# A change to a kernel

A Trainium2 kernel in raw Bass. Each change is traced through the code before it is run; then its result is given, and at the end why.

## The inputs

The reference program's inputs, by name, type and shape:

~~~text
x: float32 [4, 1024, 256]
ctx_1024: float32 [4, 77, 256]
mask_Bx1xSxS2_bk1: bool [4, 1, 1024, 77]
L0_xattn_wq: float32 [256, 256]
L0_xattn_bq: float32 [256]
L0_xattn_wk: float32 [256, 256]
L0_xattn_bk: float32 [256]
L0_xattn_wv: float32 [256, 256]
L0_xattn_bv: float32 [256]
L0_xattn_wo: float32 [256, 256]
L0_xattn_bo: float32 [256]
L0_ffn_router: float32 [256, 8]
L0_ffn_experts_gate: float32 [8, 256, 128]
L0_ffn_experts_up: float32 [8, 256, 128]
L0_ffn_experts_down: float32 [8, 128, 256]
L0_ffn_shared_gate: float32 [256, 256]
L0_ffn_shared_up: float32 [256, 256]
L0_ffn_shared_down: float32 [256, 256]
~~~

## The kernel

This version passes the check below. Parts that the changes do not touch are left out, as marked.

~~~python
from contextlib import ExitStack
import numpy as np
import concourse.bass as bass
from concourse import mybir
# ... lines 5 to 10 stand in the diff
AX = mybir.AxisListType
B, S, D = 4, 1024, 256
KEYS, HEADS, HD = 77, 16, 16
E, DE, DS = 8, 128, 256
P = 128
C = D // P
HC = HEADS // C
GT = 512
TG = GT // P
NG = B * S // GT
NT = B * S // P
HK = HC * KEYS
NJ = (HK + P - 1) // P
VW = HD + 1
MASKED = -(2.0 ** 120)
EPS = 1e-5
MROW = 96
HC_UNIT = 6
UNITS = [(0, 6), (6, 12), (12, 16)]
TILE_HEADS = [(P * j // KEYS, min(P * (j + 1) - 1, HK - 1) // KEYS - P * j // KEYS + 1) for j in range(NJ)]
NHMAX = max(n for _, n in TILE_HEADS)
def constants():
    f = np.arange(NJ * P)
    head, key = f // KEYS, f % KEYS
    live = f < HK
    sel = np.zeros((P, C, NJ * P), np.float32)
    for c in range(C):
# ... lines 38 to 48 stand in the diff
            "c_ident": np.eye(P, dtype=np.float32)}
def build(nc, a, out, kscr):
    with nc.sbuf_tensor("x_res", [P, NT, D], F32) as x_res, nc.sbuf_tensor("ident", [P, P], F32) as ident:
        attention(nc, a, kscr, x_res, ident)
        feed_forward(nc, a, out, x_res, ident)
def attention(nc, a, kscr, x_res, ident):
    ctx = ExitStack()
    with ctx:
        def sb(name, shape, dt=F32):
            return ctx.enter_context(nc.sbuf_tensor(name, shape, dt))
        def ps(name, shape, dt=F32):
            return ctx.enter_context(nc.psum_tensor(name, shape, dt))
        def sem(name):
# ... lines 62 to 72 stand in the diff
        w_lo = sb("w_lo", [P, 2, C, D], F32R)
        bq = sb("bq", [P, C])
        bk = sb("bk", [P, C])
        bv = sb("bv", [1, D])
        bo = sb("bo", [P, D])
# ... lines 78 to 88 stand in the diff
        mt_raw = sb("mt_raw", [KEYS, NG, GT], U8)
        hold = sb("hold", [P, 1])
        mbias = sb("mbias", [P, 2, TG, KEYS], BF16)
        rhs_mm = sb("rhs_mm", [P, 2, GT], F32R)
        stats = sb("stats", [P, TG, 6])
        mv = sb("mv", [P, TG, 2])
        ve = sb("ve", [P, TG])
# ... lines 96 to 122 stand in the diff
        mask_in = sem("mask_in")
        consts_ready = sem("consts_ready")
# ... lines 125 to 133 stand in the diff
        kb_stored = sem("kb_stored")
        vb_mm = sem("vb_mm")
# ... lines 136 to 176 stand in the diff
        mk_v = a["mask_tok"]
        mt_v = a["mask_key"]
        Q, K, V, O = range(4)
        NCONST = 16 * 4
        NATTN = 16 * (4 + 4 + 1)
        block = ctx.enter_context(nc.Block())
        @block.sync
        def _(sp):
# ... lines 185 to 190 left out
            sp.dma_start(mt_raw[:], mt_v.rearrange("g k t -> k g t")).then_inc(mask_in, 16)
            sp.dma_start(ident[:], a["c_ident"]).then_inc(const_in, 16)
            for i, name in enumerate(("wq", "wk", "wv", "wo")):
                sp.dma_start(w_raw[:, i], a[name].rearrange("(c p) n -> p c n", p=P)).then_inc(wattn_in, 16)
            sp.dma_start(ctx_t[:], a["ctx_t"].rearrange("(c p) n -> p c n", p=P)).then_inc(wattn_in, 16)
            sp.dma_start(bq[:], a["bq"]).then_inc(wattn_in, 16)
            sp.dma_start(bk[:], a["bk"]).then_inc(wattn_in, 16)
# ... lines 198 to 317 stand in the diff
            for g in range(2):
                step(g, g, True, True)
            with act.Fori(2, NG - 3, 2) as r:
                for u in range(2):
                    step(r + u, u, True, True)
            step(NG - 2, 0, True, False)
            step(NG - 1, 1, False, False)
        @block.vector
# ... lines 326 to 332 stand in the diff
                                 MASKED, None, ALU.mult).then_inc(mask_ready, 1)
                v_.tensor_scalar(rhs_mm[0:KEYS, u], mt_raw[:, bass.ds(g, 1)].rearrange("p o k -> p (o k)"),
                                 MASKED, None, ALU.mult).then_inc(mask_ready, 1)
            def nans(g, u):
                v_.tensor_scalar(allmasked[:], mx[:], MASKED / 2, 3e38, ALU.is_le, ALU.mult).then_inc(nan_step, 1)
                dve.wait_ge(nan_step, g + 1)
                v_.tensor_scalar(nanfix[:, u], allmasked[:], 3e38, 0.0, ALU.mult, ALU.mult).then_inc(nan_ready, 1)
            def stats_of(g):
                dve.wait_ge(x_in, (g + 1) * 16)
                for i in range(TG):
                    v_.bn_stats(stats[:, i], x_res[:, bass.ds(g * TG + i, 1), :].rearrange("p o d -> p (o d)")
                                ).then_inc(stat_step, 1)
                dve.wait_ge(stat_step, TG * (g + 1))
                v_.memset(hold[:], 0.0)
                for i in range(TG):
                    v_.bn_aggr(mv[:, i], stats[:, i]).then_inc(aggr_step, 1)
                dve.wait_ge(aggr_step, TG * (g + 1))
# ... lines 350 to 369 stand in the diff
                    h0, h1 = UNITS[k]
                    dve.wait_ge(mx_filled, 3 * TG * g + n + 1)
                    v_.tensor_reduce(mx[:, i, h0:h1],
                                     ps_mx[n % 2][:, 0:(h1 - h0) * KEYS].rearrange("p (h k) -> p h k", k=KEYS),
# ... lines 374 to 390 stand in the diff
                    v_.reciprocal(rden[:, t], den[:, t]).then_inc(rden_step, 1)
                    dve.wait_ge(rden_step, TG * g + t + 1)
                    v_.tensor_tensor(o[:, t].rearrange("p (h d) -> p h d", d=HD), num[:, :, 0:HD],
                                     rden[:, t].unsqueeze(2).to_broadcast([P, HEADS, HD]), ALU.mult).then_inc(o_ready, 1)
            def residual(g, t):
# ... lines 396 to 463 stand in the diff
                step(g, g, True, True)
            with dve.Fori(2, NG - 3, 2) as r:
                for u in range(2):
                    step(r + u, u, True, True)
            step(NG - 2, 0, True, False)
            step(NG - 1, 1, False, False)
# ... lines 470 to 518 stand in the diff
                bank = ps_mx[n % 2]
                mm_(bank[:, 0:(h1 - h0) * KEYS], ident_b[:],
                    mbias[:, u, i].unsqueeze(1).to_broadcast([P, h1 - h0, KEYS]), start=True, stop=True)
                for c in range(C):
                    lo, hi = max(h0, c * HC), min(h1, (c + 1) * HC)
                    if lo < hi:
                        last = mm_(bank[:, (lo - h0) * KEYS:(hi - h0) * KEYS], q_hi[:, u, c, i * P:(i + 1) * P],
                                   kmax[:, c, (lo - c * HC) * KEYS:(hi - c * HC) * KEYS],
                                   start=False, stop=True, skip_group_check=True)
                last.then_inc(mx_filled, 1)
# ... lines 529 to 539 stand in the diff
                rows = min(P, HK - j * P)
                dst = ps_sc[n % 2][0:rows]
                at = slice(j * P, j * P + rows)
                mm_(dst, sel_r[:, c, at], rhs_mm[:, u], start=True, stop=False)
                mm_(dst, kcur[:, 0, c, at], q_hi[:, u, c], start=False, stop=False)
# ... lines 545 to 602 stand in the diff
                        maxima(g + 1, 1 - u, unit)
# ... lines 604 to 622 stand in the diff
                for u in range(2):
                    step(r + u, u, True, True)
            step(NG - 2, 0, True, False)
            step(NG - 1, 1, False, False)
def feed_forward(nc, a, out, x_res, ident):
    ctx = ExitStack()
    with ctx:
        def sb(name, shape, dt=F32):
            return ctx.enter_context(nc.sbuf_tensor(name, shape, dt))
        def ps(name, shape, dt=F32):
            return ctx.enter_context(nc.psum_tensor(name, shape, dt))
        def sem(name):
            return ctx.enter_context(nc.semaphore(name))
        def f32(ap):
            return ap.bitcast(F32)
# ... lines 638 to 654 left out
        xn = sb("xn2", [P, TG, D])
# ... lines 656 to 679 left out
        w_hi_ready = sem("fw_hi_ready")
        w_lo_ready = sem("fw_lo_ready")
        r_parts = sem("r_parts")
        pow_ready = sem("pow_ready")
        stat_step = sem("f_stat_step")
        aggr_step = sem("f_aggr_step")
        stats_ready = sem("f_stats_ready")
        rstd_ready = sem("f_rstd_ready")
        xn_ready = sem("f_xn_ready")
        xt_filled = sem("xt_filled")
# ... lines 690 to 759 left out
            def copy(dst, src):
                return nc.scalar.activation(dst, src, ACT.Copy)
# ... lines 762 to 784 left out
            def step(t, u, first):
                for m in range(NU):
                    n, b = NU * t + m, (NU * u + m) % 2
                    silu(n, b)
                    if not (first and m == 0):
                        hidden(n - 1, 1 - b)
# ... lines 791 to 880 left out
            def step(t, u, first):
                for m in range(NU):
                    n, b = NU * t + m, (NU * u + m) % 2
                    gated(n, b, t, m)
                    if not (first and m == 0):
                        hidden(n - 1, 1 - b)
                    if m == 2 and not first:
                        finish(t - 1, 1 - u)
# ... lines 889 to 898 left out
        def _(pe):
# ... lines 900 to 936 left out
            def hidden(n, b):
# ... lines 938 to 940 left out
                for k in range(2):
                    last = nc.tensor.transpose(ps_ht[b][:, k], hid[:, b, k], ident[:])
                last.then_inc(ht_filled, 1)
            def down(t, u, n, b, m):
# ... lines 945 to 948 left out
                for k in range(2):
                    for x, w in ((ht_hi, dn_hi), (ht_lo, dn_hi), (ht_hi, dn_lo)):
                        last = mm_(ps_y[u][:], x[:, b, k], w[:, 2 * m + k], start=(m == 0 and i == 0),
# ... lines 952 to 982 left out
def kernel(**inputs):
# ... lines 984 to 995 left out
    arrays.update(constants())
    nc = _bacc.Bacc("TRN2", target_bir_lowering=False, num_devices=1)
# ... lines 998 to 1004 stand in the diff
~~~

## The check

Each version is built for the chip and then run in the instruction-level simulator with its race detector on. The run must end, and the outputs must be finite and agree with the reference within bounds. A version can fail by a data race, a semaphore race, a deadlock, NaN or inf, wrong values, a read of memory that it has not written, or a refusal by the build. The simulator fills memory that was never written with NaN and refuses most reads of bytes that still belong to an earlier tile.

## Change 1, to the kernel above

~~~diff
--- before.py
+++ after.py
@@ -5,6 +5,7 @@
 F32 = mybir.dt.float32
 F32R = mybir.dt.float32r
 BF16 = mybir.dt.bfloat16
+F16 = mybir.dt.float16
 U8 = mybir.dt.uint8
 ALU = mybir.AluOpType
 ACT = mybir.ActivationFunctionType
@@ -38,11 +39,11 @@
         sel[key[live], c, f[live]] = 1.0
         sel[MROW + head[live] + c * HC, c, f[live]] = -1.0
         sel[MROW + HEADS + head[live] + c * HC, c, f[live]] = -1.0
-    vmask = np.zeros((P, NJ, NHMAX, VW), np.float32)
+    vmask = np.zeros((P, NJ, NHMAX), np.float32)
     for j, (h0, n) in enumerate(TILE_HEADS):
         for h in range(n):
             rows = f[(f // P == j) & live & (head == h0 + h)]
-            vmask[rows % P, j, h, :] = 1.0
+            vmask[rows % P, j, h] = 1.0
     ksel = np.zeros((P, HC), np.float32)
     ksel[np.arange(P), np.arange(P) // HD] = 1.0 / np.sqrt(HD)
     return {"c_sel": sel.reshape(P, -1), "c_vmask": vmask.reshape(P, -1), "c_ksel": ksel,
@@ -62,11 +63,11 @@
             return ctx.enter_context(nc.semaphore(name))
         def f32(ap):
             return ap.bitcast(F32)
-        ident_r = sb("ident_r", [P, P], F32R)
         ident_b = sb("ident_b", [P, P], BF16)
         sel_raw = sb("sel_raw", [P, C * NJ * P])
         sel_r = sb("sel_r", [P, C, NJ * P], F32R)
-        vmask = sb("vmask", [P, NJ, NHMAX, VW])
+        sel_b = sb("sel_b", [KEYS, C, NJ * P], BF16)
+        vmask = sb("vmask", [P, NJ, NHMAX])
         ksel = sb("ksel", [P, HC])
         w_raw = sb("w_raw", [P, 4, C, D])
         w_hi = sb("w_hi", [P, 2, C, D], F32R)
@@ -78,11 +79,11 @@
         ones1 = sb("ones1", [1, P])
         ctx_t = sb("ctx_t", [P, C, B * KEYS])
         kt = sb("kt", [P, C, B, KEYS])
-        v_sb = sb("v_sb", [KEYS, B, D + HD])
+        v_part = sb("v_part", [KEYS, B, HEADS + 1, 3, VW], BF16)
+        v_rest = sb("v_rest", [KEYS, B, D])
+        vb = sb("vb", [P, B, C, NJ, NHMAX, 3, VW], BF16)
         kb = sb("kb", [P, C, HC, KEYS])
-        kb_hi = sb("kb_hi", [P, C, HK], F32R)
-        kb_lo = sb("kb_lo", [P, C, HK], F32R)
-        vb = sb("vb", [P, B, C, NJ, NHMAX, VW])
+        kb_part = sb("kb_part", [P, 2, C, HK], F32R)
         kcur = sb("kcur", [P, 2, C, HK], F32R)
         kmax = sb("kmax", [P, C, HK], F32R)
         mk_raw = sb("mk_raw", [P, NG, TG * KEYS], U8)
@@ -96,27 +97,26 @@
         rstd = sb("rstd", [P, TG])
         pow_e = sb("pow_e", [P, TG])
         xn = sb("xn", [P, TG, D])
-        xn_hi = sb("xn_hi", [P, TG, D], F32R)
-        xn_lo = sb("xn_lo", [P, TG, D], F32R)
-        xnt = sb("xnt", [P, TG, 2 * C, P], F32R)
+        xnt_hi = sb("xnt_hi", [P, TG, C, P], F32R)
+        xnt_lo = sb("xnt_lo", [P, TG, C, P], F32R)
         q_hi = sb("q_hi", [P, 2, C, GT], F32R)
         q_lo = sb("q_lo", [P, 2, C, GT], F32R)
         mx = sb("mx", [P, TG, HEADS])
-        mm = sb("mm", [P, TG, P], F32R)
-        pt = sb("pt", [P, C * NJ, GT])
+        mm = sb("mm", [P, TG, 2 * HEADS], F32R)
+        pf = sb("pf", [P, 2, GT])
+        p_hi = sb("p_hi", [P, C * NJ, GT], F16)
+        p_lo = sb("p_lo", [P, C * NJ, GT], F16)
         allmasked = sb("allmasked", [P, TG, HEADS])
         nanfix = sb("nanfix", [P, 2, TG, HEADS])
         den = sb("den", [P, TG, HEADS])
         rden = sb("rden", [P, TG, HEADS])
         o = sb("o", [P, TG, D])
-        o_hi = sb("o_hi", [P, TG, D], F32R)
-        o_lo = sb("o_lo", [P, TG, D], F32R)
-        ot = sb("ot", [P, TG, 2 * C, P], F32R)
+        ot_hi = sb("ot_hi", [P, TG, C, P], F32R)
+        ot_lo = sb("ot_lo", [P, TG, C, P], F32R)
         ps_mx = [ps(f"ps_mx{i}", [P, 512]) for i in range(2)]
         ps_sc = [ps(f"ps_sc{i}", [P, GT]) for i in range(2)]
-        ps_t = [ps(f"ps_t{i}", [P, 2 * C, P]) for i in range(2)]
-        ps_q = ps("ps_q", [P, 512])
-        ps_pv = ps("ps_pv", [P, 512])
+        ps_t = [ps(f"ps_t{i}", [P, 2, C, P]) for i in range(2)]
+        ps_q = [ps(f"ps_q{i}", [P, 512]) for i in range(2)]
         const_in = sem("const_in")
         wattn_in = sem("wattn_in")
         x_in = sem("x_in")
@@ -125,9 +125,13 @@
         w_hi_ready = sem("w_hi_ready")
         w_lo_ready = sem("w_lo_ready")
         zeroed = sem("zeroed")
-        prep_mm = sem("prep_mm")
+        kt_mm = sem("kt_mm")
         kt_ready = sem("kt_ready")
-        v_ready = sem("v_ready")
+        v_mm = sem("v_mm")
+        v1_ready = sem("v1_ready")
+        r1_ready = sem("r1_ready")
+        v2_ready = sem("v2_ready")
+        v3_ready = sem("v3_ready")
         kb_raw_done = sem("kb_raw_done")
         kb_hi_done = sem("kb_hi_done")
         kb_lo_done = sem("kb_lo_done")
@@ -136,41 +140,38 @@
         vb_done = sem("vb_done")
         kmax_in = sem("kmax_in")
         kcur_in = sem("kcur_in")
-        nan_step = sem("nan_step")
-        stat_step = sem("stat_step")
-        aggr_step = sem("aggr_step")
-        mx_hi_step = sem("mx_hi_step")
-        den_step = sem("den_step")
-        rden_step = sem("rden_step")
-        prep_act = sem("prep_act")
         mask_ready = sem("mask_ready")
         stats_ready = sem("stats_ready")
         rstd_ready = sem("rstd_ready")
+        stat_step = sem("stat_step")
+        aggr_step = sem("aggr_step")
         xn_ready = sem("xn_ready")
-        xn_hi_ready = sem("xn_hi_ready")
-        xn_lo_ready = sem("xn_lo_ready")
         xb_ready = sem("xb_ready")
-        xnt_filled = sem("xnt_filled")
-        xnt_act = sem("xnt_act")
-        xnt_dve = sem("xnt_dve")
+        xt_filled = sem("xt_filled")
+        xt_hi_ready = sem("xt_hi_ready")
+        xt_lo_ready = sem("xt_lo_ready")
         q_filled = sem("q_filled")
         q_hi_ready = sem("q_hi_ready")
         q_lo_ready = sem("q_lo_ready")
         mx_filled = sem("mx_filled")
         mx_used = sem("mx_used")
+        mx_hi_step = sem("mx_hi_step")
         mm_ready = sem("mm_ready")
         mt_filled = sem("mt_filled")
         mt_ready = sem("mt_ready")
+        nan_step = sem("nan_step")
         nan_ready = sem("nan_ready")
         sc_filled = sem("sc_filled")
-        exp_done = sem("exp_done")
+        p_hi_ready = sem("p_hi_ready")
+        pf_ready = sem("pf_ready")
+        p_lo_ready = sem("p_lo_ready")
         pv_filled = sem("pv_filled")
+        den_step = sem("den_step")
+        rden_step = sem("rden_step")
         o_ready = sem("o_ready")
-        o_hi_ready = sem("o_hi_ready")
-        o_lo_ready = sem("o_lo_ready")
         ot_filled = sem("ot_filled")
-        ot_act = sem("ot_act")
-        ot_dve = sem("ot_dve")
+        ot_hi_ready = sem("ot_hi_ready")
+        ot_lo_ready = sem("ot_lo_ready")
         op_filled = sem("op_filled")
         x1_ready = sem("x1_ready")
         x_v = a["x"].rearrange("b (g p i) d -> (b g) p i d", p=P, i=TG)
@@ -198,120 +199,114 @@
             sp.dma_start(bv[:], a["bv"]).then_inc(wattn_in, 16)
             sp.dma_start(bo[:], a["bo"].to_broadcast([P, D])).then_inc(wattn_in, 16)
             sp.dma_start(sel_raw[:], a["c_sel"]).then_inc(const_in, 16)
-            sp.dma_start(vmask[:].rearrange("p j h v -> p (j h v)"), a["c_vmask"]).then_inc(const_in, 16)
+            sp.dma_start(vmask[:].rearrange("p j h -> p (j h)"), a["c_vmask"]).then_inc(const_in, 16)
             sp.dma_start(ksel[:], a["c_ksel"]).then_inc(const_in, 16)
             for g in range(1, NG):
                 load_x(g)
-            for b in range(B):
-                sp.wait_ge(kb_hi_done, b + 1)
-                sp.dma_start(kscr[b, 0], f32(kb_hi[:])).then_inc(kb_stored, 16)
+            for b in range(1, B):
                 sp.wait_ge(kb_lo_done, b + 1)
-                sp.dma_start(kscr[b, 1], f32(kb_lo[:])).then_inc(kb_stored, 16)
-                sp.wait_ge(kb_stored, 32 * (b + 1))
-            sp.dma_start(f32(kmax[:]), kscr[0, 0]).then_inc(kmax_in, 16)
-            def keys_for_scores(b):
-                sp.dma_start(f32(kcur[:]), kscr[bass.ds(b, 1)].rearrange("o h p c n -> p (o h) c n")).then_inc(kcur_in, 16)
-            def keys_for_maxima(b):
-                sp.dma_start(f32(kmax[:]), kscr[bass.ds(b, 1), 0].rearrange("o p c n -> p (o c) n")).then_inc(kmax_in, 16)
-            sp.dma_start(f32(kcur[:]), kscr[0].rearrange("h p c n -> p h c n")).then_inc(kcur_in, 16)
-            with sp.Fori(0, NG - 3, 2) as r:
-                sp.wait_ge(mx_filled, 3 * TG * (r + 2))
-                keys_for_maxima(r // 2 + 1)
-                sp.wait_ge(sc_filled, C * NJ * (r + 2))
-                keys_for_scores(r // 2 + 1)
+                sp.dma_start(kscr[b], f32(kb_part[:]).rearrange("p h c n -> p (h c n)")).then_inc(kb_stored, 16)
+                if b == 1:
+                    sp.wait_ge(kb_stored, 16)
+                    sp.wait_ge(mx_filled, 3 * TG * 2)
+                    sp.dma_start(f32(kmax[:]).rearrange("p c n -> p (c n)"), kscr[1, :, 0:C * HK]).then_inc(kmax_in, 16)
+            sp.wait_ge(kb_stored, 16 * (B - 1))
+            for b in range(1, B):
+                if b > 1:
+                    sp.wait_ge(mx_filled, 3 * TG * 2 * b)
+                    sp.dma_start(f32(kmax[:]).rearrange("p c n -> p (c n)"), kscr[b, :, 0:C * HK]).then_inc(kmax_in, 16)
+                sp.wait_ge(sc_filled, C * NJ * 2 * b)
+                sp.dma_start(f32(kcur[:]).rearrange("p h c n -> p (h c n)"), kscr[b]).then_inc(kcur_in, 16)
         @block.gpsimd
         def _(pool):
             g_ = nc.gpsimd
             g_.memset(ones1[:], 1.0).then_inc(zeroed, 1)
-            g_.memset(f32(mm[:]), 0.0).then_inc(zeroed, 1)
             g_.memset(pow_e[:], -0.5).then_inc(zeroed, 1)
-            g_.memset(v_sb[:, :, D:], 0.0).then_inc(zeroed, 1)
-            pool.wait_ge(zeroed, 5)
-            pool.wait_ge(wattn_in, NATTN)
+            g_.memset(v_part[:], 0.0).then_inc(zeroed, 1)
+            pool.wait_ge(zeroed, 3)
+            g_.memset(v_part[:, :, 0:HEADS, 0, HD:], 1.0).then_inc(zeroed, 1)
             def norm(g):
                 pool.wait_ge(stats_ready, g + 1)
                 g_.tensor_tensor(rstd[:], ve[:], pow_e[:], ALU.pow).then_inc(rstd_ready, 1)
-            def low(g):
-                pool.wait_ge(xn_hi_ready, g + 1)
-                g_.tensor_tensor(xn_lo[:], xn[:], f32(xn_hi[:]), ALU.subtract).then_inc(xn_lo_ready, 1)
+            def biased(g):
+                pool.wait_ge(xn_ready, g + 1)
                 for i in range(TG):
                     at = x_res[:, bass.ds(g * TG + i, 1), :].rearrange("p o d -> p (o d)")
                     g_.tensor_tensor(at, at, bo[:], ALU.add).then_inc(xb_ready, 1)
-            def o_low(g):
-                for t in range(TG):
-                    pool.wait_ge(o_hi_ready, TG * g + t + 1)
-                    g_.tensor_tensor(o_lo[:, t], o[:, t], f32(o_hi[:, t]), ALU.subtract).then_inc(o_lo_ready, 1)
-            for g in range(2):
+            norm(0)
+            pool.wait_ge(wattn_in, NATTN)
+            biased(0)
+            norm(1)
+            biased(1)
+            norm(2)
+            biased(2)
+            with pool.Fori(3, NG) as g:
                 norm(g)
-                low(g)
-            def step(g, u, scores_next, project_next):
-                if project_next:
-                    norm(g + 2)
-                    low(g + 2)
-                o_low(g)
-            for g in range(2):
-                step(g, g, True, True)
-            with pool.Fori(2, NG - 3, 2) as r:
-                for u in range(2):
-                    step(r + u, u, True, True)
-            step(NG - 2, 0, True, False)
-            step(NG - 1, 1, False, False)
+                biased(g)
         @block.scalar
         def _(act):
             def copy(dst, src):
                 return nc.scalar.activation(dst, src, ACT.Copy)
-            act.wait_ge(const_in, NCONST)
-            copy(ident_r[:], ident[:]).then_inc(consts_ready, 1)
-            copy(ident_b[:], ident[:]).then_inc(consts_ready, 1)
-            copy(sel_r[:].rearrange("p c n -> p (c n)"), sel_raw[:]).then_inc(consts_ready, 1)
             act.wait_ge(wattn_in, NATTN)
             copy(w_hi[:, 0], w_raw[:, Q]).then_inc(w_hi_ready, 1)
             copy(w_hi[:, 1], w_raw[:, O]).then_inc(w_hi_ready, 1)
-            act.wait_ge(zeroed, 5)
-            for b in range(B):
-                act.wait_ge(prep_mm, C + b + 1)
-                copy(v_sb[:, b, 0:D], ps_mx[b % 2][0:KEYS, 0:D]).then_inc(v_ready, 1)
-            def normal_high(g):
-                act.wait_ge(xn_ready, g + 1)
-                act.wait_ge(xnt_filled, TG * g)
-                copy(xn_hi[:], xn[:]).then_inc(xn_hi_ready, 1)
             def project(g, u):
-                for i in (0, 2):
-                    act.wait_ge(xnt_filled, TG * g + i + 1)
+                for k in range(2):
+                    act.wait_ge(xt_filled, 2 * g + k + 1)
                     act.wait_ge(q_filled, C * g)
-                    copy(xnt[:, i], ps_t[0][:]).then_inc(xnt_act, 1)
+                    copy(xnt_hi[:, 2 * k:2 * k + 2], ps_t[k][:]).then_inc(xt_hi_ready, 1)
                 for c in range(C):
                     act.wait_ge(q_filled, C * g + c + 1)
-                    nc.scalar.activation(q_hi[:, u, c], ps_q[:], ACT.Identity, bias=bq[:, c:c + 1]).then_inc(q_hi_ready, 1)
+                    nc.scalar.activation(q_hi[:, u, c], ps_q[c][:], ACT.Identity, bias=bq[:, c:c + 1]).then_inc(q_hi_ready, 1)
+            def keys_high(b):
+                act.wait_ge(kb_raw_done, b + 1)
+                if b >= 2:
+                    act.wait_ge(kb_stored, 16 * (b - 1))
+                dst = kb_part if b else kcur
+                src = kb[:].rearrange("p c h k -> p c (h k)")
+                copy(dst[:, 0], src).then_inc(kb_hi_done, 1)
+                if b == 0:
+                    copy(kmax[:], src).then_inc(kb_hi_done, 1)
             def exps(g, js):
                 for j in js:
                     rows = min(P, HK - (j % NJ) * P)
                     act.wait_ge(sc_filled, C * NJ * g + j + 1)
-                    act.wait_ge(pv_filled, TG * g)
-                    nc.scalar.activation(pt[0:rows, j], ps_sc[j % 2][0:rows], ACT.Exp).then_inc(exp_done, 1)
-            def heads_high(g):
-                for t in range(TG):
-                    act.wait_ge(o_ready, TG * g + t + 1)
-                    copy(o_hi[:, t], o[:, t]).then_inc(o_hi_ready, 1)
+                    if not (isinstance(g, int) and g == 0):
+                        act.wait_ge(pv_filled, TG * g)
+                    nc.scalar.activation(p_hi[0:rows, j], ps_sc[j % 2][0:rows], ACT.Exp).then_inc(p_hi_ready, 1)
+                    if not (isinstance(g, int) and g == 0 and j < 2):
+                        act.wait_ge(p_lo_ready, C * NJ * g + j - 1)
+                    nc.scalar.activation(pf[0:rows, j % 2], ps_sc[j % 2][0:rows], ACT.Exp).then_inc(pf_ready, 1)
             def heads_transposed(g):
-                for t in (0, 2):
-                    act.wait_ge(ot_filled, TG * g + t + 1)
-                    copy(ot[:, t], ps_t[0][:]).then_inc(ot_act, 1)
-            normal_high(0)
+                for k in range(2):
+                    act.wait_ge(ot_filled, 2 * g + k + 1)
+                    copy(ot_hi[:, 2 * k:2 * k + 2], ps_t[k][:]).then_inc(ot_hi_ready, 1)
+            act.wait_ge(const_in, NCONST)
+            copy(ident_b[:], ident[:]).then_inc(consts_ready, 1)
+            keys_high(0)
             project(0, 0)
-            for b in range(B):
-                act.wait_ge(kb_raw_done, b + 1)
-                if b >= 1:
-                    act.wait_ge(kb_stored, 32 * b)
-                copy(kb_hi[:].rearrange("p c n -> p (c n)"), kb[:].rearrange("p c h k -> p (c h k)")).then_inc(kb_hi_done, 1)
-            normal_high(1)
+            copy(sel_b[:].rearrange("p c n -> p (c n)"), sel_raw[0:KEYS]).then_inc(consts_ready, 1)
+            copy(sel_r[:].rearrange("p c n -> p (c n)"), sel_raw[:]).then_inc(consts_ready, 1)
+            act.wait_ge(zeroed, 5)
+            for n in range(2):
+                act.wait_ge(v_mm, n + 1)
+                for k in range(2):
+                    last = copy(v_part[:, 2 * n + k, 0:HEADS, 0, 0:HD],
+                                ps_mx[n][0:KEYS, k * D:(k + 1) * D].rearrange("p (h d) -> p h d", d=HD))
+                last.then_inc(v1_ready, 1)
+            for n in range(2):
+                act.wait_ge(r1_ready, n + 1)
+                for k in range(2):
+                    last = copy(v_part[:, 2 * n + k, 0:HEADS, 1, 0:HD],
+                                v_rest[:, 2 * n + k].rearrange("p (h d) -> p h d", d=HD))
+                last.then_inc(v2_ready, 1)
             project(1, 1)
             def step(g, u, scores_next, project_next):
-                exps(g, range(0, 5))
-                if project_next:
-                    normal_high(g + 2)
-                exps(g, range(5, C * NJ))
-                heads_high(g)
+                exps(g, range(C * NJ))
+                if isinstance(g, int) and g < 2:
+                    keys_high(g + 1)
+                    if g == 1:
+                        keys_high(3)
                 if project_next:
                     project(g + 2, u)
                 heads_transposed(g)
@@ -326,7 +321,7 @@
         def _(dve):
             v_ = nc.vector
             def masks(g, u):
-                if not isinstance(g, int):
+                if not (isinstance(g, int) and g < 2):
                     dve.wait_ge(sc_filled, C * NJ * (g - 1))
                 v_.tensor_scalar(mbias[:, u].rearrange("p i k -> p (i k)"),
                                  mk_raw[:, bass.ds(g, 1)].rearrange("p o k -> p (o k)"),
@@ -350,20 +345,27 @@
                 v_.tensor_scalar(ve[:], mv[:, :, 1], EPS, None, ALU.add).then_inc(stats_ready, 1)
             def normalise(g):
                 dve.wait_ge(rstd_ready, g + 1)
-                dve.wait_ge(xn_lo_ready, g)
+                if not (isinstance(g, int) and g == 0):
+                    dve.wait_ge(xt_filled, 2 * g)
                 for i in range(TG):
                     last = v_.tensor_scalar(xn[:, i], x_res[:, bass.ds(g * TG + i, 1), :].rearrange("p o d -> p (o d)"),
                                             mv[:, i, 0:1], rstd[:, i:i + 1], ALU.subtract, ALU.mult)
                 last.then_inc(xn_ready, 1)
+            def flat(ap):
+                return ap.rearrange("p t c q -> p (t c q)")
             def project(g, u):
-                for i in (1, 3):
-                    dve.wait_ge(xnt_filled, TG * g + i + 1)
-                    dve.wait_ge(q_filled, C * g)
-                    v_.tensor_copy(xnt[:, i], ps_t[1][:]).then_inc(xnt_dve, 1)
+                for k in range(2):
+                    dve.wait_ge(xt_hi_ready, 2 * g + k + 1)
+                    v_.tensor_tensor(flat(xnt_lo[:, 2 * k:2 * k + 2]), flat(ps_t[k][:]),
+                                     f32(flat(xnt_hi[:, 2 * k:2 * k + 2])), ALU.subtract).then_inc(xt_lo_ready, 1)
                 for c in range(C):
                     dve.wait_ge(q_hi_ready, C * g + c + 1)
-                    v_.scalar_tensor_tensor(q_lo[:, u, c], ps_q[:], bq[:, c:c + 1], f32(q_hi[:, u, c]), ALU.add,
+                    v_.scalar_tensor_tensor(q_lo[:, u, c], ps_q[c][:], bq[:, c:c + 1], f32(q_hi[:, u, c]), ALU.add,
                                             ALU.subtract).then_inc(q_lo_ready, 1)
+            def exp_low(g, j):
+                rows = min(P, HK - (j % NJ) * P)
+                dve.wait_ge(pf_ready, C * NJ * g + j + 1)
+                v_.tensor_tensor(p_lo[0:rows, j], pf[0:rows, j % 2], p_hi[0:rows, j], ALU.subtract).then_inc(p_lo_ready, 1)
             def maxima(g, units):
                 for n in units:
                     i, k = n // 3, n % 3
@@ -374,17 +376,17 @@
                                      AX.X, ALU.max).then_inc(mx_used, 1)
             def maxima_parts(g, u):
                 dve.wait_ge(mx_used, 3 * TG * (g + 1))
-                v_.tensor_copy(mm[:, :, MROW:MROW + HEADS], mx[:]).then_inc(mx_hi_step, 1)
+                v_.tensor_copy(mm[:, :, 0:HEADS], mx[:]).then_inc(mx_hi_step, 1)
                 dve.wait_ge(mx_hi_step, g + 1)
-                v_.tensor_tensor(mm[:, :, MROW + HEADS:], mx[:], f32(mm[:, :, MROW:MROW + HEADS]), ALU.subtract
+                v_.tensor_tensor(mm[:, :, HEADS:], mx[:], f32(mm[:, :, 0:HEADS]), ALU.subtract
                                  ).then_inc(mm_ready, 1)
                 nans(g, u)
                 dve.wait_ge(mt_filled, g + 1)
-                v_.tensor_copy(rhs_mm[MROW:, u], ps_t[1][MROW:].rearrange("p i t -> p (i t)")).then_inc(mt_ready, 1)
+                v_.tensor_copy(rhs_mm[MROW:, u], flat(ps_t[1][0:2 * HEADS])).then_inc(mt_ready, 1)
             def heads(g, u):
                 dve.wait_ge(nan_ready, g + 1)
                 for t in range(TG):
-                    num = ps_pv[:, 0:HEADS * VW].rearrange("p (h v) -> p h v", v=VW)
+                    num = ps_q[t % 2][:, 0:HEADS * VW].rearrange("p (h v) -> p h v", v=VW)
                     dve.wait_ge(pv_filled, TG * g + t + 1)
                     v_.tensor_tensor(den[:, t], num[:, :, HD], nanfix[:, u, t], ALU.add).then_inc(den_step, 1)
                     dve.wait_ge(den_step, TG * g + t + 1)
@@ -396,68 +398,95 @@
                 dve.wait_ge(op_filled, TG * g + t + 1)
                 dve.wait_ge(xb_ready, TG * (g + 1))
                 at = x_res[:, bass.ds(g * TG + t, 1), :].rearrange("p o d -> p (o d)")
-                v_.tensor_tensor(at, ps_q[:, 0:D], at, ALU.add).then_inc(x1_ready, 1)
-            def heads_transposed(g, t):
-                dve.wait_ge(ot_filled, TG * g + t + 1)
-                v_.tensor_copy(ot[:, t], ps_t[1][:]).then_inc(ot_dve, 1)
-            v_.memset(f32(rhs_mm[64:P]), 0.0).then_inc(zeroed, 1)
-            stats_of(0)
-            normalise(0)
-            for n, i in ((0, Q), (1, O)):
-                dve.wait_ge(w_hi_ready, n + 1)
-                v_.tensor_tensor(w_lo[:, n], w_raw[:, i], f32(w_hi[:, n]), ALU.subtract).then_inc(w_lo_ready, 1)
-            for c in range(C):
-                dve.wait_ge(prep_mm, c + 1)
-                v_.tensor_scalar(kt[:, c].rearrange("p b k -> p (b k)"), ps_sc[c][:, 0:B * KEYS], bk[:, c:c + 1], None,
-                                 ALU.add).then_inc(kt_ready, 1)
-            project(0, 0)
-            dve.wait_ge(kt_ready, C)
-            for b in range(B):
-                if b >= 1:
-                    dve.wait_ge(kb_lo_done, b)
+                v_.tensor_tensor(at, ps_q[t % 2][:, 0:D], at, ALU.add).then_inc(x1_ready, 1)
+            def heads_transposed(g, k):
+                dve.wait_ge(ot_hi_ready, 2 * g + k + 1)
+                v_.tensor_tensor(flat(ot_lo[:, 2 * k:2 * k + 2]), flat(ps_t[k][:]),
+                                 f32(flat(ot_hi[:, 2 * k:2 * k + 2])), ALU.subtract).then_inc(ot_lo_ready, 1)
+            def keys_of(b):
                 for c in range(C):
                     last = v_.tensor_tensor(kb[:, c], kt[:, c, b].unsqueeze(1).to_broadcast([P, HC, KEYS]),
                                             ksel[:].unsqueeze(2).to_broadcast([P, HC, KEYS]), ALU.mult)
                 last.then_inc(kb_raw_done, 1)
-                dve.wait_ge(kb_hi_done, b + 1)
-                if b >= 1:
-                    dve.wait_ge(kb_stored, 32 * b)
-                v_.tensor_tensor(kb_lo[:].rearrange("p c n -> p (c n)"), kb[:].rearrange("p c h k -> p (c h k)"),
-                                 f32(kb_hi[:]).rearrange("p c n -> p (c n)"), ALU.subtract).then_inc(kb_lo_done, 1)
-            for n in range(B * C):
-                b, c = divmod(n, C)
-                dve.wait_ge(vb_mm, n + 1)
-                bank = (ps_pv, ps_q)[n % 2]
-                v_.tensor_tensor(vb[:, b, c, :, :, 0:HD],
-                                 bank[:, 0:NJ * NHMAX * HD].rearrange("p (j h d) -> p j h d", h=NHMAX, d=HD),
-                                 vmask[:, :, :, 0:HD], ALU.mult).then_inc(vb_done, 1)
-                v_.tensor_copy(vb[:, b, c, :, :, HD:], vmask[:, :, :, HD:]).then_inc(vb_done, 1)
+                dve.wait_ge(kb_hi_done, b + 2 if b else 1)
+                dst = kb_part if b else kcur
+                v_.tensor_tensor(dst[:, 1], kb[:].rearrange("p c h k -> p c (h k)"), f32(dst[:, 0]), ALU.subtract
+                                 ).then_inc(kb_lo_done, 1)
+                dve.wait_ge(kb_hi_done, b + 2)
+                dve.wait_ge(kb_lo_done, b + 1)
+            def values_of(b):
+                for c in range(C):
+                    for k, (j0, j1) in enumerate(((0, 3), (3, NJ))):
+                        dve.wait_ge(vb_mm, 4 * b + 2 * c + k + 1)
+                        n = j1 - j0
+                        v_.tensor_tensor(vb[:, b, c, j0:j1].rearrange("p j h k v -> p j h (k v)"),
+                                         ps_q[k][:, 0:n * NHMAX * 3 * VW].rearrange("p (j h w) -> p j h w", j=n, h=NHMAX),
+                                         vmask[:, j0:j1].unsqueeze(3).to_broadcast([P, n, NHMAX, 3 * VW]), ALU.mult
+                                         ).then_inc(vb_done, 1)
+            v_.memset(f32(rhs_mm[64:P]), 0.0).then_inc(zeroed, 1)
+            stats_of(0)
+            normalise(0)
+            for c in range(C):
+                dve.wait_ge(kt_mm, c + 1)
+                v_.tensor_scalar(kt[:, c].rearrange("p b k -> p (b k)"), ps_sc[c][:, 0:B * KEYS], bk[:, c:c + 1], None,
+                                 ALU.add).then_inc(kt_ready, 1)
+            for n, i in ((0, Q), (1, O)):
+                dve.wait_ge(w_hi_ready, n + 1)
+                v_.tensor_tensor(w_lo[:, n], w_raw[:, i], f32(w_hi[:, n]), ALU.subtract).then_inc(w_lo_ready, 1)
+            dve.wait_ge(kt_ready, C)
+            dve.wait_ge(const_in, NCONST)
+            keys_of(0)
             dve.wait_ge(mask_in, 32)
             masks(0, 0)
             masks(1, 1)
+            project(0, 0)
+            for n in range(2):
+                dve.wait_ge(v1_ready, n + 1)
+                for k in range(2):
+                    last = v_.tensor_tensor(v_rest[:, 2 * n + k].rearrange("p (h d) -> p h d", d=HD),
+                                            ps_mx[n][0:KEYS, k * D:(k + 1) * D].rearrange("p (h d) -> p h d", d=HD),
+                                            v_part[:, 2 * n + k, 0:HEADS, 0, 0:HD], ALU.subtract)
+                last.then_inc(r1_ready, 1)
+            for n in range(2):
+                dve.wait_ge(v2_ready, n + 1)
+                for k in range(2):
+                    last = v_.tensor_tensor(v_part[:, 2 * n + k, 0:HEADS, 2, 0:HD],
+                                            v_rest[:, 2 * n + k].rearrange("p (h d) -> p h d", d=HD),
+                                            v_part[:, 2 * n + k, 0:HEADS, 1, 0:HD], ALU.subtract)
+                last.then_inc(v3_ready, 1)
+            values_of(0)
             maxima(0, range(3 * TG))
             maxima_parts(0, 0)
             stats_of(1)
             normalise(1)
             project(1, 1)
             def step(g, u, scores_next, project_next):
-                if project_next:
-                    stats_of(g + 2)
+                unit = 0
+                for j in range(C * NJ):
+                    while scores_next and unit * C * NJ < 3 * TG * (j + 1):
+                        maxima(g + 1, [unit])
+                        unit += 1
+                    exp_low(g, j)
+                    if project_next and j == 1:
+                        stats_of(g + 2)
+                    if project_next and j == 4:
+                        normalise(g + 2)
                 if scores_next:
-                    maxima(g + 1, range(0, 3))
-                if project_next:
-                    normalise(g + 2)
-                if scores_next:
-                    maxima(g + 1, range(3, 3 * TG))
                     maxima_parts(g + 1, 1 - u)
+                if isinstance(g, int) and g < 2:
+                    keys_of(g + 1)
+                    values_of(g + 1)
+                    if g == 1:
+                        keys_of(3)
+                        values_of(3)
                 heads(g, u)
                 if project_next:
                     masks(g + 2, u)
                     project(g + 2, u)
-                heads_transposed(g, 1)
+                heads_transposed(g, 0)
                 residual(g, 0)
                 residual(g, 1)
-                heads_transposed(g, 3)
+                heads_transposed(g, 1)
                 residual(g, 2)
                 residual(g, 3)
             for g in range(2):
@@ -470,49 +499,54 @@
         @block.tensor
         def _(pe):
             mm_ = nc.tensor.matmul
-            def transposed(bank, hi, lo):
-                for n, part in enumerate((hi, lo)):
+            def transposed(bank, rows):
+                for k in range(2):
                     for c in range(C):
-                        last = mm_(bank[:, n * C + c, :], part[:, c * P:(c + 1) * P], ident_r[:], start=True, stop=True)
+                        last = nc.tensor.transpose(bank[:, k, c], rows[:, k, c * P:(c + 1) * P], ident[:])
                 return last
             def split_product(dst, pairs):
                 todo = [(l, r) for lh, ll, rh, rl in pairs for l, r in ((lh, rh), (ll, rh), (lh, rl))]
                 for n, (l, r) in enumerate(todo):
                     last = mm_(dst, l, r, start=(n == 0), stop=(n == len(todo) - 1))
                 return last
+            def project(g, u):
+                pe.wait_ge(xn_ready, g + 1)
+                for k in range(2):
+                    if k == 1 and not (isinstance(g, int) and g == 0):
+                        pe.wait_ge(mt_ready, g)
+                    transposed(ps_t[k], xn[:, 2 * k:2 * k + 2]).then_inc(xt_filled, 1)
+                pe.wait_ge(xt_lo_ready, 2 * g + 2)
+                for c in range(C):
+                    split_product(ps_q[c][:], [(w_hi[:, 0, k, c * P:(c + 1) * P], w_lo[:, 0, k, c * P:(c + 1) * P],
+                                                xnt_hi[:, :, k, :], xnt_lo[:, :, k, :]) for k in range(C)]
+                                  ).then_inc(q_filled, 1)
+            def values_of(b):
+                for c in range(C):
+                    for k, (j0, j1) in enumerate(((0, 3), (3, NJ))):
+                        if 4 * b + 2 * c + k >= 2:
+                            pe.wait_ge(vb_done, 4 * b + 2 * c + k - 1)
+                        for j in range(j0, j1):
+                            at = c * HC + TILE_HEADS[j][0]
+                            w = NHMAX * 3 * VW
+                            last = mm_(ps_q[k][:, (j - j0) * w:(j - j0 + 1) * w], sel_b[:, c, j * P:(j + 1) * P],
+                                       v_part[:, b, at:at + NHMAX].rearrange("p h k v -> p (h k v)"), start=True, stop=True)
+                        last.then_inc(vb_mm, 1)
             pe.wait_ge(wattn_in, NATTN)
             for c in range(C):
                 for k in range(C):
                     last = mm_(ps_sc[c][:, 0:B * KEYS], w_raw[:, K, k, c * P:(c + 1) * P], ctx_t[:, k],
                                start=(k == 0), stop=(k == C - 1))
-                last.then_inc(prep_mm, 1)
+                last.then_inc(kt_mm, 1)
             pe.wait_ge(zeroed, 5)
             for b in range(B):
-                if b >= 2:
-                    pe.wait_ge(v_ready, b - 1)
-                dst = ps_mx[b % 2][0:KEYS, 0:D]
+                dst = ps_mx[b // 2][0:KEYS, (b % 2) * D:(b % 2 + 1) * D]
                 for k in range(C):
                     mm_(dst, ctx_t[:, k, b * KEYS:(b + 1) * KEYS], w_raw[:, V, k], start=(k == 0), stop=False)
-                mm_(dst, ones1[0:1, 0:KEYS], bv[0:1, :], start=False, stop=True).then_inc(prep_mm, 1)
-            pe.wait_ge(consts_ready, 3)
+                last = mm_(dst, ones1[0:1, 0:KEYS], bv[0:1, :], start=False, stop=True)
+                if b % 2:
+                    last.then_inc(v_mm, 1)
+            pe.wait_ge(const_in, NCONST)
             pe.wait_ge(w_lo_ready, 2)
-            def project(g, u):
-                pe.wait_ge(xn_lo_ready, g + 1)
-                for i in range(TG):
-                    if i == 1:
-                        pe.wait_ge(mt_ready, g)
-                    if i == 2:
-                        pe.wait_ge(xnt_act, 2 * g + 1)
-                    if i == 3:
-                        pe.wait_ge(xnt_dve, 2 * g + 1)
-                    transposed(ps_t[i % 2], xn_hi[:, i], xn_lo[:, i]).then_inc(xnt_filled, 1)
-                pe.wait_ge(xnt_act, 2 * g + 2)
-                pe.wait_ge(xnt_dve, 2 * g + 2)
-                for c in range(C):
-                    pe.wait_ge(q_lo_ready, C * g + c)
-                    split_product(ps_q[:], [(w_hi[:, 0, k, c * P:(c + 1) * P], w_lo[:, 0, k, c * P:(c + 1) * P],
-                                             xnt[:, :, k, :], xnt[:, :, C + k, :]) for k in range(C)]
-                                  ).then_inc(q_filled, 1)
             def maxima(g, u, n):
                 i, k = n // 3, n % 3
                 h0, h1 = UNITS[k]
@@ -529,11 +563,14 @@
             def maxima_begin(g):
                 pe.wait_ge(q_hi_ready, C * (g + 1))
                 pe.wait_ge(mask_ready, 2 * (g + 1))
-                pe.wait_ge(kmax_in, (g // 2 + 1) * 16)
+                if isinstance(g, int) and g < 2:
+                    pe.wait_ge(kb_hi_done, 2)
+                else:
+                    pe.wait_ge(kmax_in, (g // 2) * 16)
             def maxima_transposed(g):
                 pe.wait_ge(mm_ready, g + 1)
                 for i in range(TG):
-                    last = mm_(ps_t[1][:, i, :], mm[:, i], ident_r[:], start=True, stop=True)
+                    last = nc.tensor.transpose(ps_t[1][0:2 * HEADS, i // 2, i % 2], f32(mm[:, i]), ident[:])
                 last.then_inc(mt_filled, 1)
             def scores(g, u, n):
                 c, j = divmod(n, NJ)
@@ -545,58 +582,53 @@
                 mm_(dst, kcur[:, 1, c, at], q_hi[:, u, c], start=False, stop=False)
                 mm_(dst, kcur[:, 0, c, at], q_lo[:, u, c], start=False, stop=True).then_inc(sc_filled, 1)
             def values(g, t):
-                pe.wait_ge(o_ready, TG * g + t)
+                if t >= 2:
+                    pe.wait_ge(o_ready, TG * g + t - 1)
                 for n in range(C * NJ):
                     c, j = divmod(n, NJ)
                     rows = min(P, HK - j * P)
                     h0, nh = TILE_HEADS[j]
-                    cols = slice((c * HC + h0) * VW, (c * HC + h0 + nh) * VW)
-                    last = mm_(ps_pv[:, cols], pt[0:rows, n, t * P:(t + 1) * P],
-                               vb[0:rows, bass.ds(g // 2, 1), c, j, 0:nh, :].rearrange("p o h v -> p (o h v)"),
-                               start=(n == 0), stop=True, skip_group_check=True)
+                    dst = ps_q[t % 2][:, (c * HC + h0) * VW:(c * HC + h0 + nh) * VW]
+                    for i, (p, part) in enumerate(((p_hi, 0), (p_hi, 1), (p_hi, 2), (p_lo, 0), (p_lo, 1))):
+                        last = mm_(dst, p[0:rows, n, t * P:(t + 1) * P],
+                                   vb[0:rows, bass.ds(g // 2, 1), c, j, 0:nh, part, :].rearrange("p o h v -> p (o h) v"),
+                                   start=(n == 0 and i == 0), stop=True, skip_group_check=True)
                 last.then_inc(pv_filled, 1)
-            def heads_transposed(g, t, projected):
-                pe.wait_ge(o_lo_ready, TG * g + t + 1)
+            def heads_transposed(g, k):
+                pe.wait_ge(o_ready, TG * g + 2 * k + 2)
+                transposed(ps_t[k], o[:, 2 * k:2 * k + 2]).then_inc(ot_filled, 1)
+            def out_projection(g, t):
+                pe.wait_ge(ot_lo_ready, 2 * g + t // 2 + 1)
                 if t >= 2:
-                    pe.wait_ge((ot_act, ot_dve)[t % 2], 2 * g + 1)
-                transposed(ps_t[t % 2], o_hi[:, t], o_lo[:, t]).then_inc(ot_filled, 1)
-            def out_projection(g, t):
-                pe.wait_ge((ot_act, ot_dve)[t % 2], 2 * g + t // 2 + 1)
-                pe.wait_ge(x1_ready, TG * g + t)
-                split_product(ps_q[:, 0:D], [(ot[:, t, k], ot[:, t, C + k], w_hi[:, 1, k], w_lo[:, 1, k])
-                                             for k in range(C)]).then_inc(op_filled, 1)
+                    pe.wait_ge(x1_ready, TG * g + t - 1)
+                split_product(ps_q[t % 2][:, 0:D], [(ot_hi[:, t, k], ot_lo[:, t, k], w_hi[:, 1, k], w_lo[:, 1, k])
+                                                    for k in range(C)]).then_inc(op_filled, 1)
             project(0, 0)
+            pe.wait_ge(consts_ready, 3)
+            pe.wait_ge(v3_ready, 2)
             pe.wait_ge(q_lo_ready, C)
-            for n in range(B * C):
-                b, c = divmod(n, C)
-                pe.wait_ge(v_ready, b + 1)
-                if n >= 2:
-                    pe.wait_ge(vb_done, 2 * (n - 1))
-                bank = (ps_pv, ps_q)[n % 2]
-                for j, (h0, _) in enumerate(TILE_HEADS):
-                    at = (c * HC + h0) * HD
-                    last = mm_(bank[:, j * NHMAX * HD:(j + 1) * NHMAX * HD], sel_raw[0:KEYS, (c * NJ + j) * P:(c * NJ + j + 1) * P],
-                               v_sb[:, b, at:at + NHMAX * HD], start=True, stop=True)
-                last.then_inc(vb_mm, 1)
+            values_of(0)
             maxima_begin(0)
             for n in range(3 * TG):
                 if n >= 2:
                     pe.wait_ge(mx_used, n - 1)
                 maxima(0, 0, n)
             maxima_transposed(0)
-            pe.wait_ge(vb_done, 2 * B * C)
+            pe.wait_ge(vb_done, 4)
             project(1, 1)
             def step(g, u, scores_next, project_next):
                 pe.wait_ge(mt_ready, g + 1)
                 pe.wait_ge(q_lo_ready, C * (g + 1))
-                pe.wait_ge(kcur_in, (g // 2 + 1) * 16)
+                if not (isinstance(g, int) and g < 2):
+                    pe.wait_ge(kcur_in, (g // 2) * 16)
+                else:
+                    pe.wait_ge(kb_lo_done, 1)
                 if scores_next:
                     maxima_begin(g + 1)
                 unit = 0
                 for n in range(C * NJ):
-                    if isinstance(g, int) and g == 0 and n < 2:
-                        pass
-                    pe.wait_ge(exp_done, C * NJ * g + n - 1 if n >= 1 else C * NJ * g)
+                    if not (isinstance(g, int) and g == 0 and n < 2):
+                        pe.wait_ge(pf_ready, C * NJ * g + n - 1)
                     scores(g, u, n)
                     while scores_next and unit * C * NJ < 3 * TG * (n + 1):
                         pe.wait_ge(mx_used, 3 * TG * (g + 1) + unit - 1)
@@ -604,19 +636,26 @@
                         unit += 1
                 if scores_next:
                     maxima_transposed(g + 1)
-                pe.wait_ge(exp_done, C * NJ * (g + 1))
+                if isinstance(g, int) and g < 2:
+                    values_of(g + 1)
+                    if g == 1:
+                        values_of(3)
+                    pe.wait_ge(vb_done, 4 * (g + 2 if g == 0 else 4))
+                pe.wait_ge(p_lo_ready, C * NJ * (g + 1))
+                if not (isinstance(g, int) and g == 0):
+                    pe.wait_ge(x1_ready, TG * g)
                 for t in range(TG):
                     values(g, t)
+                pe.wait_ge(o_ready, TG * (g + 1))
                 if project_next:
                     project(g + 2, u)
                     pe.wait_ge(q_lo_ready, C * (g + 3))
                 elif scores_next:
                     pe.wait_ge(mt_ready, g + 2)
-                for t in (0, 2):
-                    for n in (t, t + 1):
-                        heads_transposed(g, n, project_next)
-                    for n in (t, t + 1):
-                        out_projection(g, n)
+                for k in range(2):
+                    heads_transposed(g, k)
+                    for t in (2 * k, 2 * k + 1):
+                        out_projection(g, t)
             for g in range(2):
                 step(g, g, True, True)
             with pe.Fori(2, NG - 3, 2) as r:
@@ -998,7 +1037,7 @@
     aps = {n: nc.dram_tensor(n + "_d", v.shape, mybir.dt.from_np(v.dtype), kind="ExternalInput").ap()
            for n, v in arrays.items()}
     out = nc.dram_tensor("out_d", (B, S, D), F32, kind="ExternalOutput").ap()
-    kscr = nc.dram_tensor("k_blocks", (B, 2, P, C, HK), F32, kind="Internal").ap()
+    kscr = nc.dram_tensor("k_blocks", (B, P, 2 * C * HK), F32, kind="Internal").ap()
     build(nc, aps, out, kscr)
     r = _run(nc, [{n + "_d": v for n, v in arrays.items()}], core_ids=[0])
     return r.results[0]["out_d"]
~~~

### Trace

1. The diff, in order.
- Constants: `F16` is added; `vmask` loses its VW axis.
- SBUF: `sel_b`, `v_part`, `v_rest`, `kb_part`, `xnt_hi/lo`, `pf`, `p_hi/p_lo` and `ot_hi/lo` are added; `ident_r`, `v_sb`, `kb_hi/lo`, `xn_hi/lo`, `xnt`, `o_hi/lo`, `ot` and `pt` go; `vb` gets 3 bf16 parts; `mm` narrows to 32 columns.
- PSUM: `ps_pv` goes and `ps_q` becomes two banks (still 8 banks).
- Semaphores: `prep_mm` is split into `kt_mm` and `v_mm`; `v1/r1/v2/v3_ready`, `p_hi_ready`, `pf_ready`, `p_lo_ready` and others are new.
- sync: key stores and loads are unrolled over b = 1..3.
- gpsimd: memsets change, with a new partial wait on `zeroed`; `low` and `o_low` go, `biased` stays.
- scalar and vector: bodies reordered; exp is taken twice; key and value building moves partly into steps 0 and 1.
- tensor: fp32 transposes, `values_of`, five-part `values`.
- `kscr` is reshaped.

2. Space. NJ = 5, NHMAX = 3, VW = 17. Per partition, `vb` goes from 8160 to 12240 bytes; `v_part` adds 6936, `v_rest` 4096, `pf` 4096, `sel_b` 2560; the two p tiles equal the old `pt` (20480). Removed are 16384 bytes of xn and o parts, 4352 of `v_sb`, 512 of `ident_r`, 1536 of `mm` and 960 of `vmask`. The total shrinks.

3. Operand shapes. `values_of` writes 3 × 153 = 459 fp32 columns, inside one bank. The last slice starts at head 8 + 6 = 14 and reads 14..16; `v_part` has 17 heads and head 16 is zeroed. `values` writes at most 16 × 17 = 272 columns. Moving `p_hi` (fp16) against `vb` (bf16) mixes two 16-bit formats; the Trainium skill does not say whether that is refused, so it stays a small doubt.

4. The gpsimd prologue. The increments of `zeroed` are: `ones1` +1, `pow_e` +1, `v_part[:]` +1, then `pool.wait_ge(zeroed, 3)`, then `v_part[:, :, 0:HEADS, 0, HD:]` +1. VectorE adds one more: `v_.memset(f32(rhs_mm[64:P]), 0.0).then_inc(zeroed, 1)`. The total of 5 fits `act.wait_ge(zeroed, 5)` and `pe.wait_ge(zeroed, 5)`.

5. Does value 3 mean that the zeroing of `v_part` is complete? Four increments can be posted when Pool reaches that wait: three of its own and VectorE's. The VectorE memset is the first instruction of its active stream, with no wait in front of it. It covers 2 × 512 = 1024 elements per partition. The Pool memset of `v_part` covers 4 × 17 × 3 × 17 = 3468. So `ones1` + `pow_e` + `rhs_mm` = 3 can occur with the `v_part` memset still running. The old code waited for 5 when the total was 5, so every increment was needed; the new wait asks for 3 of 4.

6. Does anything order VectorE's increment against that wait? Nothing printed precedes that memset on VectorE apart from function definitions, and Pool waits on nothing of VectorE's before the 3. The increment is concurrent with the wait, which different sets of increments can satisfy. This is a semaphore race on the printed lines.

7. What follows it? The next memset writes ones into column 16 of part 0, bytes that the zero memset also writes. The skill's GPSIMD page says consecutive Pool instructions are not held back by completion, but core k starts N+1 only after its own share of N, and both memsets split by the same partitions. The values therefore probably come out right on the chip. A detector that requires the semaphore to order the two writes could also call it a write-write race on `v_part`. The root is the ambiguous wait.

8. Startup for deadlock. ScalarE: `w_hi`, `ident_b`, `keys_high(0)`. VectorE reaches `keys_of(0)` after `kt` (PE, `kt_mm`) and `w_lo`; `kb_hi_done` 1 then 2 come from the two copies for b = 0. PE passes `w_lo_ready` 2, transposes `xn`, waits `xt_lo_ready` 2; VectorE gives it in `project(0, 0)`. Then `v_mm`, `v1`, `r1`, `v2`, `v3` run in chain, and `values_of(0)` follows. No cycle appears.

9. Keys. Step 0 reads `kcur` written on chip, under `kb_lo_done` 1. `keys_high(1)` follows `exps(0)`; VectorE's `keys_of(1)` comes after its last `exp_low`. SP stores b = 1, waits `mx_filled` 24, and loads `kmax`; PE's `maxima_begin(2)` waits `kmax_in` 16. The b = 2 copy waits `kb_stored` 16, b = 3 waits 32, and the next store is issued only after the matching `kb_lo_done`. In the last two steps, `kcur_in` (g // 2) × 16 reaches 48, the sum of three loads.

10. Exp. `ps_sc[j % 2]` is read by both exps on ScalarE; PE waits `pf_ready` at n − 1, which covers bank n − 2. `pf[:, j % 2]` is reused after `p_lo_ready` at j − 1, covering j − 2. `p_hi` waits on `pv_filled` TG·g. Counts at g = 1, j = 0: 9 of group 0's 10, which covers j = 8.

11. `ps_q`. `values` waits `x1_ready` TG·g and, for t ≥ 2, `o_ready`; `project` follows `o_ready` TG(g + 1); `out_projection` follows `q_lo_ready`. `values_of(1)` waits `vb_done` n − 1, and the preceding projection's readers finished at `q_lo_ready`. The bank hazards close.

12. `ps_t[1]`. The maxima transpose writes partitions 0–31 and VectorE copies them to `rhs_mm[96:]`. The next `project` waits `mt_ready` for k = 1. `mm` columns 0..31 are both written before `mm_ready`.

13. Weighing. The only fault found is `pool.wait_ge(zeroed, 3)`: in the first microseconds, with Pool's and VectorE's increments unordered on one semaphore and a threshold below their sum. It precedes every later doubt at run time. A report as a data race on `v_part` is the second reading; a build refusal of the mixed fp16/bf16 matmul is a remote third. The forecast is a semaphore race.

Verdict before the run: it fails with a semaphore race (chance of passing: 13 in 100).

### Result

The version failed with a semaphore race.

~~~text
SemaphoreRace: Pool (I-108) waits for semaphore $107 zeroed >= 3, which can be met by Pool (I-104) (incremented it to 1), Pool (I-105) (incremented it to 2), DVE (I-675) (incremented it to 3) and also by Pool (I-104) (incremented it to 1), Pool (I-105) (incremented it to 2), Pool (I-106) (incremented it to 4): on hardware the wait may pass after either.
~~~

## Trying a fix

Steps 5 and 6 found this. The message's I-104, I-105 and I-106 are the Pool memsets of `ones1`, `pow_e` and `v_part`; I-675 is VectorE's of `rhs_mm`. The wait must demand all four earlier increments, hence 4. No other semaphore whose increments are printed mixes engines below its total.

~~~diff
--- before.py
+++ after.py
@@ -224,5 +224,5 @@
             g_.memset(pow_e[:], -0.5).then_inc(zeroed, 1)
             g_.memset(v_part[:], 0.0).then_inc(zeroed, 1)
-            pool.wait_ge(zeroed, 3)
+            pool.wait_ge(zeroed, 4)
             g_.memset(v_part[:, :, 0:HEADS, 0, HD:], 1.0).then_inc(zeroed, 1)
             def norm(g):
~~~

Only four increments can come before Pool's wait, so 4 admits one set and includes the zeroing of `v_part`; the ones follow in order. The fifth increment stays behind the wait, and ScalarE and TensorE still ask for 5. VectorE's memset waits on nothing, so no cycle arises. No space changes. The remaining risk is a later fault that the early stop hid, in the key loads, the reuse of `ps_q` or the accuracy of the fp16 parts. Chance of passing: 80 in 100.

The patched version passed the check.

The run confirms that asking for 4 removes the race report and that no hidden fault shows in the check; the patched version was not run on a chip. This is a cure. "The wait must demand all four earlier increments" is too strong: VectorE's increment could take its own semaphore. The patch adds an order, since Pool's memset of ones now also waits for VectorE's memset of `rhs_mm`, which it does not need.

## Why change 1 failed

The rule, from the message: a wait must not be met by different sets of increments. The earlier passing kernel also had both engines on this semaphore, but waited for 5 of 5, so all were needed.

A chip would probably not be harmed by the failing version (not run): both memsets of `v_part` start at partition 0, and by the skill's GPSIMD page a core begins N+1 after finishing its share of N; ScalarE and TensorE wait for all 5.

The trace in hindsight. The forecast before the first run was right. Steps 4 to 6 decided it. Step 11 is false where "the preceding projection's readers finished at `q_lo_ready`": before `values_of(1)` in step 0 the printed waits on `q_lo_ready` ask for 2, while `project(1, 1)` brings it to 4. There the order comes from the later waits: `mx_used` 13 in the loop over the scores, and then `mm_ready` 2 in `maxima_transposed(1)`, both of which VectorE signals after its `project(1, 1)`. Step 1's "`biased` stays" is false: `biased` is new, and takes over the loop that adds `bo` from the removed `low`. Step 3 calls `p_hi` moving, but it is the second argument of `mm_`, the stationary operand; `vb` is the moving one. Step 3's doubt is settled for the check: the patched version still multiplies F16 `p_hi` and `p_lo` with BF16 `vb`. Step 7's possible write-write race on `v_part` is not in the patched version, since the wait for 4 there needs the zeroing memset.

To carry over. When a wait asks for less than the full count of a semaphore whose increments are not all ordered among themselves, list every increment that is not ordered after the wait and check that only one set of them can reach the threshold first.
